# A change to a kernel

A Trainium2 kernel in raw Bass. Each change is traced through the code before it is run; then its result is given, and at the end why.

## The inputs

From the reference program:

~~~python
kernel_name = 'mk_hybrid_d1_jaxref_r4_0144c8'
~~~

The reference program's inputs, by name, type and shape:

~~~text
L0_attn_a_x: float32 [8, 1024, 256]
L0_attn_a_W_qkv: float32 [768, 256]
L0_attn_a_b_qkv: float32 [768]
L0_attn_a_W_o: float32 [256, 256]
L0_attn_a_b_o: float32 [256]
L0_attn_b_W_qkv: float32 [256, 768]
L0_attn_b_W_out: float32 [256, 256]
L0_attn_b_b_out: float32 [256]
L0_ffn_w_gate: float32 [704, 256]
L0_ffn_w_up: float32 [704, 256]
L0_ffn_w_down: float32 [256, 704]
~~~

## The kernel

This version passes the check below. Parts that the changes do not touch are left out, as marked.

~~~python
from contextlib import ExitStack
import numpy as np
import concourse.bass as bass
from concourse import mybir
F32 = mybir.dt.float32
BF16 = mybir.dt.bfloat16
ALU = mybir.AluOpType
ACT = mybir.ActivationFunctionType
AX = mybir.AxisListType
P = 128
BATCH, T, D = 8, 1024, 256
H, DH = 16, 16
F = 704
BLK = 16
TOK = BATCH * T
NT = TOK // P
DC = D // P
QT = T // P
HQ = 4
# ... lines 20 to 22 left out
SCALE = DH ** -0.5
NEG = -1e30
WINDOW, STRIDE = 128, 64
F_CHUNKS = [(0, 128), (128, 128), (256, 128), (384, 128), (512, 96), (608, 96)]
WROWS = 88
# ... lines 28 to 31 left out
UP = float(2 ** 22)
TIE_DOWN = 1.0 - 2.0 ** -23
class Tile:
    def __init__(self, pair, u):
        self.t = pair * 2 + u
        self.half = pair
        self.p = u
# ... lines 39 to 52 left out
def need(eng, sem, value):
    if isinstance(value, int) and value <= 0:
        return
    eng.wait_ge(sem, value)
# ... lines 57 to 62 left out
class Core:
    def __init__(self, nc, ctx):
        self.nc, self.ctx, self.named = nc, ctx, {}
    def sb(self, name, shape, dt=F32):
        return self.ctx.enter_context(self.nc.sbuf_tensor(name, shape, dt))
    def sem(self, name):
        if name not in self.named:
            self.named[name] = self.ctx.enter_context(self.nc.semaphore(name))
        return self.named[name]
    def zero_semaphores(self):
        nums = sorted(x.num for x in self.named.values())
        runs = [[nums[0], nums[0] + 1]]
        for n in nums[1:]:
            if n == runs[-1][1]:
                runs[-1][1] = n + 1
            else:
                runs.append([n, n + 1])
        with self.nc.Block() as block:
            @block.gpsimd
            def _(pool):
                for first, end in runs:
                    pool.sem_clear(range(first, end))
    def sems(self, name, n=2):
        return [self.sem(f"{name}{i}") for i in range(n)]
def blocks(ap):
# ... lines 88 to 212 stand in the diff
    with ExitStack() as mem:
# ... lines 214 to 219 stand in the diff
        xT = sb("xT", [P, DC, A4, P])
        vs = sb("vs", [P, NG, A4, HQ * DH])
        part = [sb(f"part{j}_", [P, NCH, W], BF16) for j in range(3)]
        rest = sb("rest", [P, NCH, W])
        if rope:
            tab = sb("tab", [P, 2, T], n=1)[0]
            turned = sb("turned", [P, NCH, W])
            prod = sb("prod", [P, 2, 4, W], n=1)[0]
        ps_xT = bank[:, 0:2, :].rearrange("p c (a t) -> p c a t", t=P)
        ps_qk = bank[:, 2:6, :]
        ps_v = bank[:, 6:8, :].rearrange("p b (a n) -> p (b a) n", a=2)
        s = {k: core.sem(f"{name[0]}_{k}") for k in (
# ... lines 232 to 237 left out
        x_v = x_dram.rearrange("(u a p) d -> u p a d", a=A4, p=P)
        v_v = v_dram.rearrange("b g p (c a) n -> b c p g a n", a=A4)
        if rope:
            parts_v = parts_dram.rearrange("j (q p e) (u t) -> j u q p e t", p=P, e=2, t=W)
        else:
            parts_v = parts_dram.rearrange("j (q e p) (u t) -> j u q p e t", p=P, e=2, t=W)
        with nc.Block() as block:
            @block.sync
            def _(sp):
                if rope:
                    sp.dma_start(tab[:, :, :], rope_dram.rearrange("p (w t) -> p w t", w=2)).then_inc(s["tab_loaded"], 16)
                def step(at):
# ... lines 250 to 255 stand in the diff
                        for q in range(2):
                            for j in range(3):
                                sp.wait_ge(s[f"part{j}_ready"], k.t * NCH + 2 * q + 2)
# ... lines 259 to 264 stand in the diff
                        sp.wait_ge(part_stored[j][q], 32 * (NU // 2))
            @block.gpsimd
# ... lines 267 to 272 stand in the diff
                        need(pool, part_stored[2][c.p], c.half * 32)
                    nc.gpsimd.tensor_tensor(part[2][c.p][:, i, :], rest[c.p][:, i, :], part[1][c.p][:, i, :],
                                            ALU.subtract).then_inc(s["part2_ready"], 1)
                def even(m, i):
                    pool.wait_ge(s["prod_ready"], m.t * 4 + 2 * i + 1)
                    need(pool, s["rest_ready"], (m.t - 2) * NCH + 2 * i + 1)
                    nc.gpsimd.tensor_tensor(turned[m.p][:, 2 * i, :], prod[:, i, 0, :], prod[:, i, 1, :],
                                            ALU.subtract).then_inc(s["even_ready"], 1)
                def step(at):
                    k, m, c = at(NORM), at(MUL), at(CUT)
                    if k:
                        pool.wait_ge(s["var_ready"], k.t + 1)
                        nc.gpsimd.tensor_tensor(rstd[k.p][:, :], var[k.p][:, :], half[:, :],
                                                ALU.pow).then_inc(s["rstd_ready"], 1)
                    if c:
                        for i in range(2 if rope else 4):
                            last_part(c, i)
                    if rope and m:
                        even(m, 0)
                    if rope and c:
                        for i in (2, 3):
                            last_part(c, i)
                    if rope and m:
                        even(m, 1)
                in_line(NU, STORE, step)
            @block.vector
            def _(dve):
                def stats(k):
# ... lines 301 to 307 left out
                    nc.vector.tensor_scalar(var[k.p][:, :], mv[k.p][:, :, 1], EPS, None,
                                            ALU.add).then_inc(s["var_ready"], 1)
                def make_shift(k):
                    dve.wait_ge(s["rstd_ready"], k.t + 1)
                    nc.vector.scalar_tensor_tensor(shift[k.p][:, :], mv[k.p][:, :, 0], -1.0, rstd[k.p][:, :],
                                                   ALU.mult, ALU.mult).then_inc(s["shift_ready"], 1)
                def cut(c, i):
                    dve.wait_ge(s["part0_ready"], c.t * NCH + i + 1)
                    need(dve, s["part2_ready"], (c.t - 2) * NCH + i + 1)
                    if rope:
                        nc.vector.tensor_tensor(rest[c.p][:, i, :], turned[c.p][:, i, :], part[0][c.p][:, i, :],
                                                ALU.subtract).then_inc(s["rest_ready"], 1)
                    else:
                        nc.vector.scalar_tensor_tensor(rest[c.p][:, i, :], ps_qk[:, i, :], bias_col[:, i:i + 1],
                                                       part[0][c.p][:, i, :], ALU.add,
                                                       ALU.subtract).then_inc(s["rest_ready"], 1)
                def products(m, i):
# ... lines 325 to 329 left out
                    nc.vector.tensor_tensor(prod[:, i, 1, :], ps_qk[:, 2 * i + 1, :], sin,
                                            ALU.mult).then_inc(s["prod_ready"], 1)
                    nc.vector.tensor_tensor(prod[:, i, 2, :], ps_qk[:, 2 * i, :], sin, ALU.mult)
                    nc.vector.tensor_tensor(prod[:, i, 3, :], ps_qk[:, 2 * i + 1, :], cos,
                                            ALU.mult).then_inc(s["prod_ready"], 1)
                def odd(m, i):
                    dve.wait_ge(s["prod_ready"], m.t * 4 + 2 * i + 2)
                    need(dve, s["part0_ready"], (m.t - 2) * NCH + 2 * i + 2)
                    nc.vector.tensor_tensor(turned[m.p][:, 2 * i + 1, :], prod[:, i, 2, :], prod[:, i, 3, :],
                                            ALU.add).then_inc(s["odd_ready"], 1)
                def add_bias(m):
                    dve.wait_ge(s["v_done"], m.t + 1)
                    need(dve, v_stored[m.p], m.half * 16)
                    nc.vector.tensor_tensor(
                        vs[m.p][:, :, :, :].rearrange("p g a n -> p a g n"), ps_v.rearrange("p a (g n) -> p a g n", g=NG),
                        bias_v[:, :].rearrange("p (g n) -> p g n", g=NG).unsqueeze(1).to_broadcast(
                            [P, A4, NG, HQ * DH]), ALU.add).then_inc(s["v_ready"], 1)
                def step(at):
                    k, m, c, done = at(NORM), at(MUL), at(CUT), at(STORE)
                    if not rope:
# ... lines 350 to 353 left out
                        if c:
                            cut(c, 0)
                        if k:
                            make_shift(k)
# ... lines 358 to 363 stand in the diff
                    if c:
                        cut(c, 0)
                        cut(c, 1)
                    if k:
# ... lines 368 to 372 left out
                        cut(c, 2)
                        cut(c, 3)
                    if m:
                        products(m, 1)
# ... lines 377 to 383 stand in the diff
                    if i == 0:
                        need(act, part_stored[0][c.p], c.half * 32)
                    if rope:
                        act.wait_ge(s[("even_ready", "odd_ready")[i % 2]], c.t * 2 + i // 2 + 1)
                        nc.scalar.activation(part[0][c.p][:, i, :], turned[c.p][:, i, :],
                                             ACT.Copy).then_inc(s["part0_ready"], 1)
                    else:
                        act.wait_ge(s["qk_done"], c.t * NCH + i + 1)
                        nc.scalar.activation(part[0][c.p][:, i, :], ps_qk[:, i, :], ACT.Identity,
                                             bias=bias_col[:, i:i + 1]).then_inc(s["part0_ready"], 1)
                def next_part(c, i):
# ... lines 395 to 397 left out
                    nc.scalar.activation(part[1][c.p][:, i, :], rest[c.p][:, i, :],
                                         ACT.Copy).then_inc(s["part1_ready"], 1)
                def normalise(k, a):
# ... lines 401 to 403 left out
                    ins = nc.scalar.activation(xn[k.p][:, a, :], xin[k.p][:, a, :], ACT.Identity,
                                               bias=shift[k.p][:, a:a + 1], scale=rstd[k.p][:, a:a + 1])
                    if a == A4 - 1:
                        ins.then_inc(s["xn_ready"], 1)
                def step(at):
                    k, t, c, done = at(NORM), at(TURN), at(CUT), at(STORE)
                    if rope and done:
                        act.wait_ge(s["v_done"], done.t + 1)
                        need(act, v_stored[done.p], done.half * 16)
                        nc.scalar.activation(vs[done.p][:, :, :, :].rearrange("p g a n -> p a g n"),
                                             ps_v.rearrange("p a (g n) -> p a g n", g=NG), ACT.Copy).then_inc(s["v_ready"], 1)
# ... lines 415 to 434 left out
                    if t:
                        act.wait_ge(s["xT_turned"], t.t + 1)
                        need(act, s["v_done"], t.t - 1)
                        nc.scalar.activation(xT[t.p][:, :, :, :], ps_xT, ACT.Copy).then_inc(s["xT_copied"], 1)
                    if c and rope:
# ... lines 440 to 446 stand in the diff
                    m, t = at(MUL), at(TURN)
                    if m:
                        pe.wait_ge(s["xT_copied"], m.t + 1)
                        for i in range(NCH):
# ... lines 451 to 454 left out
                            for c in range(DC):
                                ins = nc.tensor.matmul(ps_qk[:, i, :], w_sb[:, c, i * P:(i + 1) * P],
                                                       xT[m.p][:, c, :, :].rearrange("p a t -> p (a t)"),
                                                       start=(c == 0), stop=(c == DC - 1))
                            ins.then_inc(s["qk_done"], 1)
                    if t:
                        pe.wait_ge(s["xn_ready"], t.t + 1)
                        need(pe, s["xT_copied"], t.t)
                        for c in range(DC):
                            for a in range(A4):
                                ins = nc.tensor.transpose(ps_xT[:, c, a, :], xn[t.p][:, a, c * P:(c + 1) * P],
                                                          ident[:, :])
                        ins.then_inc(s["xT_turned"], 1)
                    if m:
                        need(pe, s["v_ready"], m.t)
                        for a in range(A4):
                            for c in range(DC):
# ... lines 472 to 478 stand in the diff
        units += [((h,), q, 0, (q + 1) * P, False) for h in range(HQ)]
    for q in range(4, QT):
        units += [((h,), q, 0, 4 * P, False) for h in range(HQ)]
        rest = (q - 3) * P
# ... lines 483 to 498 left out
LAST_EXP = {kc: max(i for i, u in enumerate(EXP_UNITS) if u[0:2] == kc) for kc in {u[0:2] for u in EXP_UNITS}}
BANKS = 3
PROBS = 4
# ... lines 502 to 517 left out
        key, cost, _, eater, eat = streams[n][heads[n]]
# ... lines 519 to 526 left out
def dense_order():
    maxs, exps, pvs = [], [], []
    for i, (heads, q, k0, kw, _) in enumerate(MAX_UNITS):
        cols = len(heads) * kw
# ... lines 531 to 534 left out
    for i, (k, c, heads, _, w) in enumerate(EXP_UNITS):
        cols = len(heads) * w
        after = [("exp", i - BANKS)] if i >= BANKS else ["rows"]
# ... lines 538 to 540 left out
    for (k, c), i in sorted(LAST_EXP.items()):
        cols = (c + 1) * 4 * P - max(k * P, c * 4 * P)
        pvs.append((("pv", k, c), 1.67 * cols + 20, [("exp", i)], None, 0))
    return weave([exps, maxs, pvs], {"rows": 3000}, 220, 300)
def attend_stage(nc, core, bank, name, parts_dram, v_dram, o_dram, rden_dram, ident, ident_b, mask):
    with ExitStack() as mem:
        def sb(nm, shape, dt=F32, n=2):
            return [mem.enter_context(nc.sbuf_tensor(f"{name}_{nm}{i}", shape, dt)) for i in range(n)]
# ... lines 549 to 555 left out
        rows = sb("rows", [HQ * QT, 3, P], BF16)
        left = sb("left", [HQ * QT, P])[0]
# ... lines 558 to 580 left out
        with nc.Block() as block:
# ... lines 582 to 635 left out
            def _(pool):
                for r in range(RING):
                    nc.gpsimd.memset(ks[r][KROWS:P, :, :], 1.0).then_inc(s["ones_set"], 1)
                pool.wait_ge(s["ones_set"], RING)
                for r in range(2):
                    nc.gpsimd.memset(vq[r][:, :, DH:2 * DH, :], 1.0).then_inc(s["ones_set"], 1)
                nc.gpsimd.memset(spare[:, :], 0.0).then_inc(s["ones_set"], 1)
                pool.wait_ge(s["ones_set"], RING + 3)
                def group(b, g, more):
                    n = b * NG + g
                    for k in range(QT):
                        if not (isinstance(b, int) and n == 0 and k < 2):
                            pool.wait_ge(s["diag_cleared"], upto(b, g, QT, k - 1))
                        pool.wait_ge(s["exp_done"], upto(b, g, N_EXP, LAST_EXP[k, k // 4] + 1))
                        nc.gpsimd.tensor_tensor(spare[:, k % 2:k % 2 + 1], spare[:, 2:3], spare[:, 2:3], ALU.add)
                        d = prob[k % PROBS][:, :, 0:P]
                        nc.gpsimd.affine_select(out=d, in_=d, compare_op=ALU.is_ge, fill=0.0, base=0,
                                                pattern=[[0, HQ], [1, P]], channel_multiplier=-1
                                                ).then_inc(s["diag_cleared"], 1)
                batches(pool, group)
            @block.vector
            def _(dve):
                def maxima(b, g):
                    n, p = b * NG + g, g % 2
                    for i, (heads, q, k0, kw, second) in enumerate(MAX_UNITS):
                        src = ps_m[i % BANKS][:, 0:len(heads) * kw].rearrange("p (h k) -> p h k", k=kw)
                        dst = (nmax2[p][:, heads[0]:heads[-1] + 1, q - 4] if second
# ... lines 663 to 669 left out
                    src = ps_m[i % BANKS][0:HQ * QT, 0:P]
# ... lines 671 to 688 left out
            def _(act):
                def group(b, g, more):
                    n = b * NG + g
                    for i, (k, c, heads, q0, w) in enumerate(EXP_UNITS):
                        if EXP_UNITS[i - 1][0] != k and not (isinstance(b, int) and n == 0 and k < PROBS):
                            act.wait_ge(s["pv_done"], upto(b, g, QT, k - PROBS + 1))
                        act.wait_ge(s["exp_scores"], upto(b, g, N_EXP, i + 1))
                        src = ps_e[i % BANKS][:, 0:len(heads) * w].rearrange("p (h t) -> p h t", t=w)
                        dst = prob[k % PROBS][:, heads[0]:heads[-1] + 1, q0:q0 + w]
                        nc.scalar.activation(dst, src, ACT.Exp, scale=SCALE).then_inc(s["exp_done"], 1)
                    act.wait_ge(s["pv_done"], (n + 1) * QT)
                    if not (isinstance(b, int) and n < 2):
                        act.wait_ge(o_stored[g % 2], (b * 2 + g // 2) * 16)
                    nc.scalar.activation(o_sb[g % 2][:, :], ps_o.rearrange("p c t -> p (c t)"),
                                         ACT.Copy).then_inc(s["o_copied"], 1)
                batches(act, group)
# ... lines 705 to 783 left out
FAR = NGLOB - 4
# ... lines 785 to 787 left out
def sparse_order():
    maxs, exps, pvs = [], [], []
    for i, u in enumerate(NEAR_MAX):
        cols = 2 * u[3] if u else 6 * HQ * FAR
# ... lines 792 to 798 left out
    for i, (k, h, *w) in enumerate(NEAR_EXP):
        last[k] = i
        cols = 2 * w[0] if w else 4 * P
        after = [("exp", i - 2)] if i > 1 else ["rows"]
# ... lines 803 to 811 left out
def attend_sparse_stage(nc, core, bank, name, parts_dram, v_dram, o_dram, rden_dram, ident, ident_b,
                        masks_dram, own_dram):
    with ExitStack() as mem:
        def sb(nm, shape, dt=F32, n=2):
            return [mem.enter_context(nc.sbuf_tensor(f"{name}_{nm}{i}", shape, dt)) for i in range(n)]
# ... lines 817 to 831 left out
        rows = sb("rows", [HQ * QT, 3, P], BF16)
        left = sb("left", [HQ * QT, P], n=1)[0]
# ... lines 834 to 1194 left out
def feed_stage(nc, core, bank, name, o_dram, rden_dram, x_dram, x1_dram, out_dram, wo_sb, brow, pick, ident,
               wgT, wuT, wdT):
    with ExitStack() as mem:
        def sb(nm, shape, dt=F32, n=2):
            return [mem.enter_context(nc.sbuf_tensor(f"{name}_{nm}{i}", shape, dt)) for i in range(n)]
# ... lines 1200 to 1236 left out
        with nc.Block() as block:
            @block.sync
            def _(sp):
                sp.dma_start(den[:, :], sums_of(o_dram, BATCH - 1)).then_inc(s["den_loaded"], 16)
                def step(at):
                    if (k := at(LOAD)):
                        if isinstance(k.t, int) and k.t == 3:
                            sp.wait_ge(s["rden_ready"], 1)
                            sp.dma_start(by_tile(rden_dram, BATCH - 1), den[:, :]).then_inc(s["rden_stored"], 16)
                        if isinstance(k.t, int) and k.t == 7:
                            sp.wait_ge(s["rden_stored"], 16)
                        need(sp, s["on_ready"], k.t - 1)
                        for c in range(DC):
                            heads = slice(c * H // DC, (c + 1) * H // DC)
                            sp.dma_start(onum[k.p][:, c, :], o_h[heads, 0:DH, tokens(k)]).then_inc(o_loaded[k.p], 16)
                            sp.dma_start(rden[k.p][:, c, :], rden_dram[heads, tokens(k)].unsqueeze(1).to_broadcast(
                                [H // DC, DH, P])).then_inc(o_loaded[k.p], 16)
                        need(sp, s["x1_ready"], k.t - 1)
                        sp.dma_start(xin[k.p][:, :], tiled(x_dram)[k.t]).then_inc(x_loaded[k.p], 16)
                    if (k := at(X1_STORE)):
                        sp.wait_ge(s["x1_ready"], k.t + 1)
                        sp.dma_start(tiled(x1_dram)[k.t], x1[k.p][:, :]).then_inc(x1_stored[k.p], 16)
                    if (k := at(X1_LOAD)):
                        sp.wait_ge(x1_stored[k.p], (k.half + 1) * 16)
                        need(sp, s["x2_ready"], k.t - 1)
                        sp.dma_start(x1_back[k.p][:, :], tiled(x1_dram)[k.t]).then_inc(x1_loaded[k.p], 16)
                    if (k := at(STORE)):
                        sp.wait_ge(s["x2_ready"], k.t + 1)
                        sp.dma_start(tiled(out_dram)[k.t], x2[k.p][:, :]).then_inc(x2_stored[k.p], 16)
                pipeline(sp, NT, STORE, step)
                for p in range(2):
                    sp.wait_ge(x2_stored[p], 16 * (NT // 2))
            @block.gpsimd
            def _(pool):
                nc.gpsimd.memset(mhalf[:, :], -0.5).then_inc(s["const_ready"], 1)
                pool.wait_ge(s["const_ready"], 1)
                def scaled_back(kind, dst, k):
                    pool.wait_ge(s[f"{kind}_scaled"], k.t * 2 + 2)
                    need(pool, s[f"{kind}q_turned"], k.t - 1)
                    nc.gpsimd.tensor_tensor(blocks(dst), blocks(q[kind, "v2"][:, :]), spread(q[kind, "s22"][:, :]),
                                            ALU.mult).then_inc(s[f"{kind}q_ready"], 1)
                def step(at):
                    if (k := at(TURN_X)):
                        scaled_back("x", xq[k.p][:, :], k)
                    if (k := at(PROJ)):
                        pool.wait_ge(s["var_ready"], k.t + 1)
                        nc.gpsimd.tensor_tensor(rstd[k.p][:, :], var[k.p][:, :], mhalf[:, :],
                                                ALU.pow).then_inc(s["rstd_ready"], 1)
                    if (k := at(QUANT_H)):
                        scaled_back("h", hq[k.p][:, :], k)
                pipeline(pool, NT, STORE, step)
            @block.vector
            def _(dve):
                def b(kind, nm):
                    return q[kind, nm][:, :]
                def block_amax(kind, src):
                    nc.vector.tensor_reduce(b(kind, "amax"), blocks(src), AX.X, ALU.max,
                                            apply_absolute_value=True).then_inc(s[f"{kind}_steps"], 1)
# ... lines 1295 to 1297 left out
                    nc.vector.tensor_scalar(b(kind, "s22"), b(kind, "amax"), UP / 6.0, 1e-12 * UP, ALU.mult,
                                            ALU.max).then_inc(s[f"{kind}_steps"], 1)
# ... lines 1300 to 1304 left out
                    nc.vector.scalar_tensor_tensor(blocks(b(kind, "v2")), blocks(src), TIE_DOWN,
                                                   spread(b(kind, "rinv")), ALU.mult,
                                                   ALU.mult).then_inc(s[f"{kind}_scaled"], 1)
                def round_up(kind, t):
                    dve.wait_ge(s[f"{kind}_mag"], t + 1)
                    nc.vector.scalar_tensor_tensor(b(kind, "sum"), b(kind, "mag"), 1.0, b(kind, "v2"), ALU.max,
                                                   ALU.add).then_inc(s[f"{kind}_steps"], 1)
                def round_off(kind, t):
                    dve.wait_ge(s[f"{kind}_steps"], t * 4 + 4)
                    nc.vector.scalar_tensor_tensor(b(kind, "v2"), b(kind, "mag"), 1.0, b(kind, "sum"), ALU.max,
                                                   ALU.subtract, reverse1=True).then_inc(s[f"{kind}_scaled"], 1)
# ... lines 1316 to 1380 left out
            def _(act):
                def step(at):
# ... lines 1383 to 1387 left out
                    if (k := at(QUANT_H)):
                        act.wait_ge(s["h_scaled"], k.t * 2 + 1)
                        nc.scalar.activation(q["h", "mag"][:, :], q["h", "v2"][:, :], ACT.Abs,
                                             scale=UP).then_inc(s["h_mag"], 1)
                    if (k := at(PROJ)):
                        act.wait_ge(s["shift_ready"], k.t + 1)
                        need(act, s["x_scaled"], k.t * 2 - 3)
                        nc.scalar.activation(xn[k.p][:, :], x1[k.p][:, :], ACT.Identity, bias=shift[k.p][:, :],
                                             scale=rstd[k.p][:, :]).then_inc(s["xn_ready"], 1)
# ... lines 1397 to 1401 left out
                    if (k := at(SCALE_X)):
                        act.wait_ge(s["x_scaled"], k.t * 2 + 1)
                        nc.scalar.activation(q["x", "mag"][:, :], q["x", "v2"][:, :], ACT.Abs,
                                             scale=UP).then_inc(s["x_mag"], 1)
                    if (k := at(TURN_H)):
                        act.wait_ge(s["hq_turned"], k.t + 1)
                        need(act, s["down_done"], k.t - 1)
                        nc.scalar.activation(hT[k.p][:, 0:4, :], ps_h[:, 0:4, :], ACT.Copy).then_inc(s["hq_copied"], 1)
                        nc.scalar.activation(hT[k.p][0:96, 4:6, :], ps_h[0:96, 4:6, :],
                                             ACT.Copy).then_inc(s["hq_copied"], 1)
                pipeline(act, NT, STORE, step)
            @block.tensor
            def _(pe):
# ... lines 1415 to 1421 left out
                def step(at):
                    if (k := at(UP_)):
                        pe.wait_ge(s["xq_copied"], k.t + 1)
                        need(pe, s["silu_ready"], k.t)
                        wide(ps_g, wgT, k).then_inc(s["gate_done"], 1)
# ... lines 1427 to 1436 left out
                    if (k := at(UP_)):
                        need(pe, s["h_ready"], k.t)
                        wide(ps_u, wuT, k).then_inc(s["up_done"], 1)
# ... lines 1440 to 1452 left out
                    if (k := at(DOWN)):
# ... lines 1454 to 1459 left out
                        for c, (c0, cw) in enumerate(F_CHUNKS):
                            ins = nc.tensor.matmul(ps_y, hT[k.p][0:cw, c, :], wdT[0:cw, c, :], start=(c == 0),
                                                   stop=(c == len(F_CHUNKS) - 1))
                        ins.then_inc(s["down_done"], 1)
                pipeline(pe, NT, STORE, step)
def build(nc, x, A_w, A_b, A_bcol, A_wo, A_bo, B_w, B_wo, B_bo, w_gate, w_up, w_down, ident_d, identb_d, mask_d,
          rope_d, smasks_d, own_d, out):
    def dram(name, shape, dt=F32):
        return nc.dram_tensor(name, shape, dt).ap()
    parts = [dram(f"parts_{l}", (3, 2 * D, TOK), BF16) for l in "AB"]
# ... lines 1470 to 1472 left out
    x1 = [dram(f"x1_{l}", (TOK, D)) for l in "AB"]
    x_mid = dram("x_mid", (TOK, D))
    xf, outf = x.rearrange("b t d -> (b t) d"), out.rearrange("b t d -> (b t) d")
    with ExitStack() as ctx:
        core = Core(nc, ctx)
        bank = ctx.enter_context(nc.psum_tensor("bank", [P, 8, 512], F32))
        ident, ident_b = core.sb("ident", [P, P]), core.sb("ident_b", [P, P], BF16)
        mask_sb = core.sb("mask_sb", [P, P], BF16)
        w_sb, wo_sb, bo_sb = ([core.sb(f"{n}{l}", sh) for l in "AB"]
                              for n, sh in (("w_sb", [P, DC, 3 * D]), ("wo_sb", [P, DC, D]), ("bo_sb", [P, D])))
# ... lines 1483 to 1504 stand in the diff
                attend_sparse_stage(nc, core, bank, f"a{nm}", parts[i], v[i], o[i], rden[i], ident, ident_b,
                                    smasks_d, own_d)
            feed_stage(nc, core, bank, f"f{nm}", o[i], rden[i], src, x1[i], dst, wo_sb[i], brow[i], pick,
                       ident, wgT, wuT, wdT)
# ... lines 1509 to 1517 left out
    return np.eye(P, dtype=np.float32), mask, rope
def kernel(**inputs):
# ... lines 1520 to 1524 left out
    ident, mask, rope = constants()
# ... lines 1526 to 1549 left out
~~~

## The check

Each version is built for the chip and then run in the instruction-level simulator with its race detector on. The run must end, and the outputs must be finite and agree with the reference within bounds. A version can fail by a data race, a semaphore race, a deadlock, NaN or inf, wrong values, a read of memory that it has not written, or a refusal by the build. The simulator fills memory that was never written with NaN and refuses most reads of bytes that still belong to an earlier tile.

## Change 1, to the kernel above

~~~diff
--- before.py
+++ after.py
@@ -88,125 +88,134 @@
     return ap.rearrange("p (b k) -> p b k", k=BLK)
 def spread(ap):
     return ap.unsqueeze(2).to_broadcast([ap.shape[0], ap.shape[1], BLK])
-def weight_stage(nc, core, bank, const_loads, w_gate, w_up, w_down, ident, wgT, wuT, wdT, bo_sb, brow, pick):
-    with ExitStack() as mem:
+class Weights:
+    def __init__(self, nc, core, mem, bank, first_loads, later_loads, w_gate, w_up, w_down, ident, wgT, wuT, wdT,
+                 bo_sb, brow, pick):
         def sb(name, shape, dt=F32):
             return mem.enter_context(nc.sbuf_tensor(name, shape, dt))
-        rows = {"g": WROWS, "u": WROWS, "d": P}
+        self.nc, self.bank, self.ident, self.bo_sb, self.brow, self.pick = nc, bank, ident, bo_sb, brow, pick
+        self.first_loads, self.later_loads = first_loads, later_loads
+        self.sources = (("g", w_gate, 8), ("u", w_up, 8), ("d", w_down, 2))
+        self.rows = rows = {"g": WROWS, "u": WROWS, "d": P}
         cols = {"g": 8 * D, "u": 8 * D, "d": 2 * F}
-        w, v2, mag, sum_ = ({k: sb(f"{nm}_{k}", [rows[k], cols[k]]) for k in "gud"} for nm in ("w", "wv2", "wm", "ws"))
-        amax, s22, rinv = ({k: sb(f"{nm}_{k}", [rows[k], cols[k] // BLK]) for k in "gud"}
-                           for nm in ("wa", "wsc", "wr"))
-        loaded = {k: core.sem(f"w_loaded_{k}") for k in "gud"}
-        consts = core.sem("consts_loaded")
-        steps = {k: core.sem(f"w_steps_{k}") for k in "gud"}
-        mag_made = core.sem("w_mag_made")
-        quantised = {k: core.sem(f"w_quantised_{k}") for k in "gud"}
-        turned = core.sem("w_turned")
-        copied = core.sem("w_copied")
-        cleared = core.sem("w_rows_cleared")
-        bias_steps = core.sem("w_bias_steps")
-        whole = [sb(f"bias_bf{j}", [P, D], BF16) for j in range(2)]
-        left = sb("bias_left", [P, D])
-        turns = []
-        for k, dst in (("g", wgT), ("u", wuT)):
-            for a in range(8):
+        self.w, self.v2 = ({k: sb(f"{nm}_{k}", [rows[k], cols[k]]) for k in "gud"} for nm in ("w", "wv2"))
+        mag, sum_ = sb("wm", [P, 8 * D]), sb("ws", [P, 8 * D])
+        self.mag, self.sum = ({k: x[0:rows[k], 0:cols[k]] for k in "gud"} for x in (mag, sum_))
+        self.amax, self.s22, self.rinv = ({k: sb(f"{nm}_{k}", [rows[k], cols[k] // BLK]) for k in "gud"}
+                                          for nm in ("wa", "wsc", "wr"))
+        self.whole = [sb(f"bias_bf{j}", [P, D], BF16) for j in range(2)]
+        self.left = sb("bias_left", [P, D])
+        self.first, self.consts = core.sem("first_loaded"), core.sem("consts_loaded")
+        self.loaded = {k: core.sem(f"w_loaded_{k}") for k in "gud"}
+        self.steps = {k: core.sem(f"w_steps_{k}") for k in "gud"}
+        self.quantised = {k: core.sem(f"w_quantised_{k}") for k in "gud"}
+        self.mag_made, self.turned, self.copied = core.sem("w_mag_made"), core.sem("w_turned"), core.sem("w_copied")
+        self.cleared, self.bias_steps = core.sem("w_rows_cleared"), core.sem("w_bias_steps")
+        self.turns = []
+        for k, out in (("g", wgT), ("u", wuT)):
+            for i in range(8):
                 for c in range(DC):
-                    turns.append((k, a * D + c * P, P, dst[:, c, a * WROWS:(a + 1) * WROWS]))
-        for a in range(2):
+                    self.turns.append((k, i * D + c * P, P, out[:, c, i * WROWS:(i + 1) * WROWS]))
+        for i in range(2):
             for c, (c0, cw) in enumerate(F_CHUNKS):
-                turns.append(("d", a * F + c0, cw, wdT[0:cw, c, a * P:(a + 1) * P]))
-        with nc.Block() as block:
-            @block.sync
-            def _(sp):
-                for k, src, parts in (("g", w_gate, 8), ("u", w_up, 8), ("d", w_down, 2)):
-                    sp.dma_start(w[k][:, :].rearrange("p (a k) -> p a k", a=parts),
-                                 src.rearrange("(a p) k -> p a k", p=rows[k])).then_inc(loaded[k], 16)
-                for dst, src in const_loads:
-                    sp.dma_start(dst, src).then_inc(consts, 16)
-                sp.wait_ge(consts, 16 * len(const_loads))
-            @block.scalar
-            def _(act):
-                for i, k in enumerate("gud"):
-                    act.wait_ge(steps[k], 4)
-                    nc.scalar.activation(mag[k][:, :], v2[k][:, :], ACT.Abs, scale=UP).then_inc(mag_made, 1)
-                for i, (k, c0, cw, dst) in enumerate(turns):
-                    act.wait_ge(turned, i + 1)
-                    src = bank[0:cw, i % 8, 0:rows[k]]
-                    nc.scalar.activation(dst, src, ACT.Copy).then_inc(copied, 1)
-            def scaled_back(eng, k):
-                eng.tensor_tensor(blocks(w[k][:, :]), blocks(v2[k][:, :]), spread(s22[k][:, :]),
-                                  ALU.mult).then_inc(quantised[k], 1)
-            @block.gpsimd
-            def _(pool):
-                for row in brow:
-                    nc.gpsimd.memset(row[:, :], 0.0).then_inc(cleared, 1)
-                nc.gpsimd.memset(pick[:, :], 0.0).then_inc(cleared, 1)
-                pool.wait_ge(cleared, 3)
-                for j in range(3):
-                    nc.gpsimd.memset(pick[32 * j:32 * j + 1, :], 1.0).then_inc(cleared, 1)
-                pool.wait_ge(cleared, 6)
-                for k in "gu":
-                    pool.wait_ge(steps[k], 6)
-                    scaled_back(nc.gpsimd, k)
-            @block.vector
-            def _(dve):
-                def scale(k):
-                    dve.wait_ge(loaded[k], 16)
-                    nc.vector.tensor_reduce(amax[k][:, :], blocks(w[k][:, :]), AX.X, ALU.max,
-                                            apply_absolute_value=True).then_inc(steps[k], 1)
-                    dve.wait_ge(steps[k], 1)
-                    nc.vector.tensor_scalar(s22[k][:, :], amax[k][:, :], UP / 6.0, 1e-12 * UP, ALU.mult,
-                                            ALU.max).then_inc(steps[k], 1)
-                    dve.wait_ge(steps[k], 2)
-                    nc.vector.reciprocal(rinv[k][:, :], s22[k][:, :]).then_inc(steps[k], 1)
-                    dve.wait_ge(steps[k], 3)
-                    nc.vector.scalar_tensor_tensor(blocks(v2[k][:, :]), blocks(w[k][:, :]), TIE_DOWN,
-                                                   spread(rinv[k][:, :]), ALU.mult, ALU.mult).then_inc(steps[k], 1)
-                def round_to_grid(k):
-                    dve.wait_ge(mag_made, "gud".index(k) + 1)
-                    nc.vector.scalar_tensor_tensor(sum_[k][:, :], mag[k][:, :], 1.0, v2[k][:, :], ALU.max,
-                                                   ALU.add).then_inc(steps[k], 1)
-                    dve.wait_ge(steps[k], 5)
-                    nc.vector.scalar_tensor_tensor(v2[k][:, :], mag[k][:, :], 1.0, sum_[k][:, :], ALU.max,
-                                                   ALU.subtract, reverse1=True).then_inc(steps[k], 1)
-                scale("g")
-                scale("u")
-                round_to_grid("g")
-                scale("d")
-                round_to_grid("u")
-                round_to_grid("d")
-                dve.wait_ge(steps["d"], 6)
-                scaled_back(nc.vector, "d")
-                dve.wait_ge(consts, 16 * len(const_loads))
-                dve.wait_ge(cleared, 6)
-                for l in range(2):
-                    nc.vector.tensor_copy(brow[l][0:1, :], bo_sb[l][0:1, :])
-                    nc.vector.tensor_copy(whole[0][:, :], bo_sb[l][:, :]).then_inc(bias_steps, 1)
-                    dve.wait_ge(bias_steps, l * 4 + 1)
-                    nc.vector.tensor_tensor(left[:, :], bo_sb[l][:, :], whole[0][:, :],
-                                            ALU.subtract).then_inc(bias_steps, 1)
-                    dve.wait_ge(bias_steps, l * 4 + 2)
-                    nc.vector.tensor_copy(brow[l][32:33, :], left[32:33, :])
-                    nc.vector.tensor_copy(whole[1][:, :], left[:, :]).then_inc(bias_steps, 1)
-                    dve.wait_ge(bias_steps, l * 4 + 3)
-                    nc.vector.tensor_tensor(brow[l][64:65, :], left[64:65, :], whole[1][64:65, :],
-                                            ALU.subtract).then_inc(bias_steps, 1)
-                    dve.wait_ge(bias_steps, l * 4 + 4)
-            @block.tensor
-            def _(pe):
-                pe.wait_ge(consts, 16 * len(const_loads))
-                for i, (k, c0, cw, dst) in enumerate(turns):
-                    pe.wait_ge(quantised[k], 1)
-                    if i >= 8:
-                        pe.wait_ge(copied, i - 7)
-                    r = rows[k]
-                    nc.tensor.transpose(bank[0:cw, i % 8, 0:r], w[k][:, c0:c0 + cw],
-                                        ident[0:r, 0:r]).then_inc(turned, 1)
+                self.turns.append(("d", i * F + c0, cw, wdT[0:cw, c, i * P:(i + 1) * P]))
+    def turn_slot(self, i):
+        return self.bank[:, i % 8 // 4, i % 4 * P:(i % 4 + 1) * P]
+    def load_first(self, sp):
+        for dst, src in self.first_loads:
+            sp.dma_start(dst, src).then_inc(self.first, 16)
+    def load_later(self, sp):
+        for k, src, parts in self.sources:
+            sp.dma_start(self.w[k][:, :].rearrange("p (a k) -> p a k", a=parts),
+                         src.rearrange("(a p) k -> p a k", p=self.rows[k])).then_inc(self.loaded[k], 16)
+        for dst, src in self.later_loads:
+            sp.dma_start(dst, src).then_inc(self.consts, 16)
+    def wait_first(self, eng):
+        eng.wait_ge(self.first, 16 * len(self.first_loads))
+    def wait_later(self, eng):
+        eng.wait_ge(self.consts, 16 * len(self.later_loads))
+    def clear_rows(self, pool):
+        nc = self.nc
+        for row in self.brow:
+            nc.gpsimd.memset(row[:, :], 0.0).then_inc(self.cleared, 1)
+        nc.gpsimd.memset(self.pick[:, :], 0.0).then_inc(self.cleared, 1)
+        pool.wait_ge(self.cleared, 3)
+        for j in range(3):
+            nc.gpsimd.memset(self.pick[32 * j:32 * j + 1, :], 1.0).then_inc(self.cleared, 1)
+        pool.wait_ge(self.cleared, 6)
+    def on_vector(self, dve, t):
+        nc = self.nc
+        if t in (1, 3, 7):
+            k = {1: "g", 3: "u", 7: "d"}[t]
+            dve.wait_ge(self.loaded[k], 16)
+            nc.vector.tensor_reduce(self.amax[k][:, :], blocks(self.w[k][:, :]), AX.X, ALU.max,
+                                    apply_absolute_value=True).then_inc(self.steps[k], 1)
+            dve.wait_ge(self.steps[k], 1)
+            nc.vector.tensor_scalar(self.s22[k][:, :], self.amax[k][:, :], UP / 6.0, 1e-12 * UP, ALU.mult,
+                                    ALU.max).then_inc(self.steps[k], 1)
+            dve.wait_ge(self.steps[k], 2)
+            nc.vector.reciprocal(self.rinv[k][:, :], self.s22[k][:, :]).then_inc(self.steps[k], 1)
+        if t in (2, 4, 8):
+            k = {2: "g", 4: "u", 8: "d"}[t]
+            dve.wait_ge(self.steps[k], 3)
+            nc.vector.scalar_tensor_tensor(blocks(self.v2[k][:, :]), blocks(self.w[k][:, :]), TIE_DOWN,
+                                           spread(self.rinv[k][:, :]), ALU.mult, ALU.mult).then_inc(self.steps[k], 1)
+        if t in (5, 9, 12):
+            k = {5: "g", 9: "u", 12: "d"}[t]
+            dve.wait_ge(self.mag_made, "gud".index(k) + 1)
+            nc.vector.scalar_tensor_tensor(self.sum[k], self.mag[k], 1.0, self.v2[k][:, :], ALU.max,
+                                           ALU.add).then_inc(self.steps[k], 1)
+        if t in (6, 10, 13):
+            k = {6: "g", 10: "u", 13: "d"}[t]
+            dve.wait_ge(self.steps[k], 5)
+            nc.vector.scalar_tensor_tensor(self.v2[k][:, :], self.mag[k], 1.0, self.sum[k], ALU.max,
+                                           ALU.subtract, reverse1=True).then_inc(self.steps[k], 1)
+        if t in (11, 14, 15):
+            k = {11: "g", 14: "u", 15: "d"}[t]
+            dve.wait_ge(self.steps[k], 6)
+            nc.vector.tensor_tensor(blocks(self.w[k][:, :]), blocks(self.v2[k][:, :]), spread(self.s22[k][:, :]),
+                                    ALU.mult).then_inc(self.quantised[k], 1)
+    def bias_rows(self, dve):
+        nc, brow, bo_sb, left, whole, steps = self.nc, self.brow, self.bo_sb, self.left, self.whole, self.bias_steps
+        self.wait_later(dve)
+        dve.wait_ge(self.cleared, 6)
+        for l in range(2):
+            nc.vector.tensor_copy(brow[l][0:1, :], bo_sb[l][0:1, :])
+            nc.vector.tensor_copy(whole[0][:, :], bo_sb[l][:, :]).then_inc(steps, 1)
+            dve.wait_ge(steps, l * 4 + 1)
+            nc.vector.tensor_tensor(left[:, :], bo_sb[l][:, :], whole[0][:, :], ALU.subtract).then_inc(steps, 1)
+            dve.wait_ge(steps, l * 4 + 2)
+            nc.vector.tensor_copy(brow[l][32:33, :], left[32:33, :])
+            nc.vector.tensor_copy(whole[1][:, :], left[:, :]).then_inc(steps, 1)
+            dve.wait_ge(steps, l * 4 + 3)
+            nc.vector.tensor_tensor(brow[l][64:65, :], left[64:65, :], whole[1][64:65, :],
+                                    ALU.subtract).then_inc(steps, 1)
+            dve.wait_ge(steps, l * 4 + 4)
+    def on_scalar(self, act, t):
+        if t in (3, 7, 11):
+            i = (3, 7, 11).index(t)
+            k = "gud"[i]
+            act.wait_ge(self.steps[k], 4)
+            if i:
+                act.wait_ge(self.steps["gud"[i - 1]], 6)
+            self.nc.scalar.activation(self.mag[k], self.v2[k][:, :], ACT.Abs, scale=UP).then_inc(self.mag_made, 1)
+    def turn(self, pe):
+        for i, (k, c0, cw, _) in enumerate(self.turns):
+            pe.wait_ge(self.quantised[k], 1)
+            if i >= 8:
+                pe.wait_ge(self.copied, i - 7)
+            r = self.rows[k]
+            self.nc.tensor.transpose(self.turn_slot(i)[0:cw, 0:r], self.w[k][:, c0:c0 + cw],
+                                     self.ident[0:r, 0:r]).then_inc(self.turned, 1)
+    def copy_turned(self, act):
+        for i, (k, _, cw, dst) in enumerate(self.turns):
+            act.wait_ge(self.turned, i + 1)
+            self.nc.scalar.activation(dst, self.turn_slot(i)[0:cw, 0:self.rows[k]], ACT.Copy).then_inc(self.copied, 1)
 def in_line(count, last_lag, step):
     for s in range(count + last_lag):
         step(lambda lag, s=s: Tile((s - lag) // 2, (s - lag) % 2) if 0 <= s - lag < count else None)
-def project_stage(nc, core, bank, name, x_dram, w_sb, bias_col, bias_v, rope_dram, ident, parts_dram, v_dram):
+def project_stage(nc, core, bank, name, x_dram, w_sb, bias_col, bias_v, rope_dram, ident, parts_dram, v_dram,
+                  weights=None):
     A4, W, NCH = 4, 4 * P, 4
     NU = TOK // W
     rope = rope_dram is not None
@@ -214,6 +223,7 @@
         def sb(nm, shape, dt=F32, n=2):
             return [mem.enter_context(nc.sbuf_tensor(f"{name}_{nm}{i}", shape, dt)) for i in range(n)]
         xin, xn = sb("xin", [P, A4, D]), sb("xn", [P, A4, D])
+        extra = Weights(nc, core, mem, bank, *weights) if weights else None
         st, mv = sb("st", [P, A4, 6]), sb("mv", [P, A4, 2])
         var, rstd, shift = sb("var", [P, A4]), sb("rstd", [P, A4]), sb("shift", [P, A4])
         half = sb("mhalf", [P, A4], n=1)[0]
@@ -250,6 +260,10 @@
                     if (k := at(LOAD)):
                         need(sp, s["xn_ready"], k.t - 1)
                         sp.dma_start(xin[k.p][:, :, :], x_v[k.t]).then_inc(x_loaded[k.p], 16)
+                        if extra and k.t == 0:
+                            extra.load_first(sp)
+                        if extra and k.t == 1:
+                            extra.load_later(sp)
                     if (k := at(STORE)):
                         sp.wait_ge(s["v_ready"], k.t + 1)
                         sp.dma_start(v_v[k.t // 2, k.t % 2], vs[k.p][:, :, :, :]).then_inc(v_stored[k.p], 16)
@@ -259,6 +273,8 @@
                                 sp.dma_start(parts_v[j, k.t, q],
                                              part[j][k.p][:, 2 * q:2 * q + 2, :]).then_inc(part_stored[j][k.p], 16)
                 in_line(NU, STORE, step)
+                if extra:
+                    extra.wait_later(sp)
                 for q in range(2):
                     sp.wait_ge(v_stored[q], 16 * (NU // 2))
                     for j in range(3):
@@ -267,6 +283,8 @@
             def _(pool):
                 nc.gpsimd.memset(half[:, :], -0.5).then_inc(s["const_ready"], 1)
                 pool.wait_ge(s["const_ready"], 1)
+                if extra:
+                    extra.clear_rows(pool)
                 def last_part(c, i):
                     pool.wait_ge(s["part1_ready"], c.t * NCH + i + 1)
                     if i == 0:
@@ -358,6 +376,8 @@
                         if c:
                             for i in range(1, NCH):
                                 cut(c, i)
+                        if extra and k:
+                            extra.on_vector(dve, k.t)
                         return
                     if k:
                         stats(k)
@@ -377,7 +397,11 @@
                         odd(m, 1)
                 if rope:
                     dve.wait_ge(s["tab_loaded"], 16)
+                if extra:
+                    extra.wait_first(dve)
                 in_line(NU, STORE, step)
+                if extra:
+                    extra.bias_rows(dve)
             @block.scalar
             def _(act):
                 def first_part(c, i):
@@ -440,7 +464,13 @@
                         next_part(c, 2)
                     if c:
                         next_part(c, 3)
+                    if extra and k:
+                        extra.on_scalar(act, k.t)
+                if extra:
+                    extra.wait_first(act)
                 in_line(NU, STORE, step)
+                if extra:
+                    extra.copy_turned(act)
             @block.tensor
             def _(pe):
                 def step(at):
@@ -472,7 +502,11 @@
                                 ins = nc.tensor.matmul(ps_v[:, a, :], xT[m.p][:, c, a, :], w_sb[:, c, 2 * D:3 * D],
                                                        start=(c == 0), stop=(c == DC - 1))
                         ins.then_inc(s["v_done"], 1)
+                if extra:
+                    extra.wait_first(pe)
                 in_line(NU, STORE, step)
+                if extra:
+                    extra.turn(pe)
 def max_units():
     units = [((0, 1, 2, 3), 0, 0, P, False), ((0, 1), 1, 0, 2 * P, False), ((2, 3), 1, 0, 2 * P, False)]
     for q in (2, 3):
@@ -1483,22 +1517,22 @@
         b_v, b_col = core.sb("b_v", [P, D]), core.sb("b_col", [P, 4])
         wgT, wuT = core.sb("wgT", [P, DC, F]), core.sb("wuT", [P, DC, F])
         wdT = core.sb("wdT", [P, len(F_CHUNKS), D])
-        loads = [(ident[:, :], ident_d), (ident_b[:, :], identb_d),
-                 (mask_sb[:, :], mask_d),
-                 (b_v[:, :], A_b[2 * D:3 * D].partition_broadcast(P)),
-                 (b_col[:, :], A_bcol)]
-        for i, (w, wo, bo) in enumerate(((A_w, A_wo, A_bo), (B_w, B_wo, B_bo))):
-            loads += [(w_sb[i][:, :, :], w.rearrange("(c p) n -> p c n", p=P)),
-                      (wo_sb[i][:, :, :], wo.rearrange("(c p) n -> p c n", p=P)),
+        first = [(ident[:, :], ident_d), (w_sb[0][:, :, :], A_w.rearrange("(c p) n -> p c n", p=P)),
+                 (b_col[:, :], A_bcol), (b_v[:, :], A_b[2 * D:3 * D].partition_broadcast(P))]
+        later = [(ident_b[:, :], identb_d), (mask_sb[:, :], mask_d),
+                 (w_sb[1][:, :, :], B_w.rearrange("(c p) n -> p c n", p=P))]
+        for i, (wo, bo) in enumerate(((A_wo, A_bo), (B_wo, B_bo))):
+            later += [(wo_sb[i][:, :, :], wo.rearrange("(c p) n -> p c n", p=P)),
                       (bo_sb[i][:, :], bo.partition_broadcast(P))]
         brow, pick = [core.sb(f"bias_row{l}", [P, D], BF16) for l in "AB"], core.sb("bias_pick", [P, P], BF16)
-        weight_stage(nc, core, bank, loads, w_gate, w_up, w_down, ident, wgT, wuT, wdT, bo_sb, brow, pick)
+        weights = (first, later, w_gate, w_up, w_down, ident, wgT, wuT, wdT, bo_sb, brow, pick)
         for i, (src, dst) in enumerate(((xf, x_mid), (x_mid, outf))):
             nm = "AB"[i]
             if i:
                 core.zero_semaphores()
             project_stage(nc, core, bank, f"p{nm}", src, w_sb[i], b_col if i == 0 else None,
-                          b_v if i == 0 else None, None if i == 0 else rope_d, ident, parts[i], v[i])
+                          b_v if i == 0 else None, None if i == 0 else rope_d, ident, parts[i], v[i],
+                          weights if i == 0 else None)
             if i == 0:
                 attend_stage(nc, core, bank, f"a{nm}", parts[i], v[i], o[i], rden[i], ident, ident_b, mask_sb)
             else:
~~~

### Trace

1. The hunks, in order.
 - `weight_stage` becomes class `Weights`. `mag` and `sum_` become shared buffers `wm` and `ws`. `turn_slot` maps transposes to banks 0 and 1, four 128-column slots each. Loads split into `first` and `later`. The g and u scale-back moves from Pool to Vector.
 - `project_stage` gains `weights`, and allocates `extra` in `mem`.
 - SP: `load_first` at k.t 0, `load_later` at k.t 1, `wait_later` after `in_line`.
 - Pool: `clear_rows`.
 - Vector: `on_vector(dve, k.t)` in the non-rope branch, `wait_first`, `bias_rows`.
 - Scalar: `on_scalar`, `wait_first`, `copy_turned`.
 - PE: `wait_first`, `turn`.
 - `build`: the constants are divided into two lists, and layer A gets `weights`.

2. Space. Per partition the weights take w 8192+8192+5632 = 22016 B, v2 the same, `wm`+`ws` 16384 B, three scale sets 4128 B, bias pieces 2048 B: 66592 B. Project takes xin/xn 16384, xT 8192, vs 8192 (NG = 4), parts 24576, rest 16384: about 74 KB. Persistent tensors add about 39 KB. The total of about 180 KB is well under the roughly 208 KiB usable.

3. Are the constants loaded before their readers? `first` has 4 DMAs, so `wait_first` wants 64, and all 4 increments are needed to reach it. PE waits for it before using `ident` and `w_sb[0]`, Scalar before `bias_col`, Vector before `bias_v`. SP issues them at LOAD 0, where `need(sp, s["xn_ready"], -1)` does not block. No circular wait arises.

4. `later` has 3 + 4 = 7 DMAs, 112. SP waits for 112 before its block ends, and `bias_rows` waits for it before reading `bo_sb`. Its list still covers `ident_b`, `mask_sb`, `w_sb[1]` and both `wo_sb`. Nothing from the old list is lost.

5. Vector schedule. NU = 8192/512 = 16, so k.t runs 0 to 15 and every key up to 15 is met. For g: t=1 raises steps to 3 after `loaded`; t=2 makes v2, steps 4; Scalar at 3 waits 4 and makes mag; Vector at 5 waits `mag_made` 1, steps 5; t=6 gives 6; t=11 scales back. For u: 3, 4, Scalar 7, Vector 9, 10, 14. For d: 7, 8, Scalar 11, Vector 12, 13, 15.

6. Can these waits lock? Scalar at 7 needs steps u 4 (Vector t=4) and steps g 6 (Vector t=6), both from earlier Vector steps. Scalar at 11 needs steps d 4 (t=8) and steps u 6 (t=10). Vector at 9 and 12 needs Scalar's 7 and 11. Each wait points to an earlier pipeline unit.

7. Shared `wm`: u's mag could overwrite g's while Vector still reads it. The line `act.wait_ge(self.steps["gud"[i - 1]], 6)` puts the write after the last g read; d follows u likewise. Shared `ws`: u's sum at t=9 waits `mag_made` 2, which follows steps g 6, the completion of the read of `sum`. At t=12 `mag_made` 3 follows steps u 6. Both buffers are ordered by completion, not by issue.

8. In-place `w` at t=11: its earlier reader incremented steps to 4, and the wait for 6 lies beyond it. `s22` and `v2` are complete too. The tensor_tensor operands are SBUF fp32 starting at partition 0, legal on Vector.

9. Pool: `clear_rows` makes 2+1 increments, waits 3, then 3 more and waits 6; `bias_rows` waits `cleared` 6. The four-step `bias_steps` chain per layer is unchanged: 1 to 4, then 5 to 8.

10. PE's `turn` writes banks 0 and 1, which `ps_xT` also owns. Has Scalar finished copying the last xT? MUL of unit 15 ran `pe.wait_ge(s["xT_copied"], 16)`, so yes. Scalar and Vector may still read `ps_qk` in banks 2 to 5 or `ps_v` in 6 and 7, untouched by `turn`.

11. The slots themselves. Transpose i writes bank (i%8)//4, columns (i%4)*128 onward; widths are 88 or 128, so byte ranges do not overlap. Reuse: i=8 waits `copied` 1, so slot 0 has been read. By address the reuse is ordered.

12. By bank? The old `bank[0:cw, i % 8, ...]` gave one transpose per bank. Now i = 0..3 share bank 0. PE can issue 0 to 7 with no `copied` wait, since `quantised["g"]` comes from Vector t=11. Scalar reaches `copy_turned` and copies slot 0, then `copied` is 1. PE then starts transpose 8 into slot 0 of bank 0, while Scalar goes on to slot 1 of bank 0, needing only `turned` 2. Nothing orders that write against that read.

13. A middle trip: transpose 17 (bank 0, slot 1) waits `copied` 10, so copies 0 to 9 are done. The next copy, 10, is slot 2, also bank 0. The pattern holds for 3 of every 4 copies. The sequence has 32 + 12 = 44 transposes; the last, 43 (slot 3), waits 36, and copy 36 is slot 4, bank 1: different. Most earlier ones collide. For g and u cw is 128, so all four quadrants are shared by both engines.

14. The Trainium skill's PSUM page says a TensorE write and a ScalarE read of one bank × quadrant at once raises `PSUM_COLLISION`, disjoint columns included, and asks for guards by bank, not address. The waits here guard by address only. PE and Scalar are separate engines; `copied` i-7 leaves the next copy free.

15. `copy_turned` destinations: g and u write 88-column bands of `wgT`/`wuT`, d writes `wdT[0:cw]`; the readers are in a later block. Layer B gets `weights=None`, so `extra` is None everywhere there.

16. Weighing: space, load waits, Vector chain and shared buffers hold. The one fault is in the `turn`/`copy_turned` pair, PE writing a bank that Scalar reads, first at transpose 8 against copy 1. The overlap arises on the natural schedule and no wait excludes it. The forecast is a data race of the bank-conflict kind; the remaining doubt is whether the check judges accesses by bank or by bytes, since byte ranges are properly ordered.

Verdict before the run: it fails with a data race (chance of passing: 35 in 100).

### Result

The version failed with a data race.

~~~text
PsumBankConflict: PSUM bank conflict (core 0): Activation READ(bank) and the earlier PE WRITE(bank) both use PSUM bank 0, partitions 0-31, and nothing orders them: the earlier instruction is PE instruction #388 and engine Activation is only synchronized with PE instructions through #385.
Prior Instruction I-2123 :  PE Matmult wait:S[w_quantised_g]>=1 out=[dt.float32@bank_set+384:[[4096, 128], [1, 88]]] in=[dt.float32@ident_set:[[128, 88], [1, 88]], dt.float32@w_g_set+384:[[2048, 88], [1, 128]]] start_tensor_calc=True stop_tensor_calc=True is_transpose=True tile_size=(128, 128) tile_position=(0, 0)  update:S[w_turned]++1
Current Instruction I-1520 : ACT Activation wait:S[w_turned]>=1 out=[dt.float32@wgT_set:[[1408, 128], [1, 88]]] in=[dt.float32@bank_set:[[4096, 128], [1, 88]], 0, 1, 0] func=ActivationFunctionType.Copy  update:S[w_copied]++1
~~~

## Trying a fix

Step 12 found this fault. The message catches its first pair: the write at bank_set+384 is transpose 3, slot 3 of bank 0, against copy 0, whose `w_turned` >= 1 orders Activation only through PE #385. Both the copy's wait and the reuse wait must cover a bank's four slots.

~~~diff
--- before.py
+++ after.py
@@ -204,5 +204,5 @@
             pe.wait_ge(self.quantised[k], 1)
             if i >= 8:
-                pe.wait_ge(self.copied, i - 7)
+                pe.wait_ge(self.copied, i // 4 * 4 - 4)
             r = self.rows[k]
             self.nc.tensor.transpose(self.turn_slot(i)[0:cw, 0:r], self.w[k][:, c0:c0 + cw],
@@ -210,5 +210,5 @@
     def copy_turned(self, act):
         for i, (k, _, cw, dst) in enumerate(self.turns):
-            act.wait_ge(self.turned, i + 1)
+            act.wait_ge(self.turned, i // 4 * 4 + 4)
             self.nc.scalar.activation(dst, self.turn_slot(i)[0:cw, 0:self.rows[k]], ACT.Copy).then_inc(self.copied, 1)
 def in_line(count, last_lag, step):
~~~

Copies 0 to 3 wait for four transposes, and transposes 8 to 11 wait for four copies, so each bank has one engine at a time. The 44 turns make eleven whole groups, so the last copies ask for 44 and the last transposes for copied 36; no wait is out of reach, and banks alternate without a cycle. No space is added. The remaining risk is a fault elsewhere in the new weight code that this one hid. Chance of passing: 88 in 100.

The patched version passed the check.

The pass confirms that ordering PE and Scalar by whole banks is enough, and that no second fault in the weight code stops the check; it was not run on a chip. The patch cures the fault and keeps four slots per bank. It gives up the overlap of copies and transposes within one bank; PE may still fill one bank while Scalar drains the other. The run does not test the two waits apart. "The message catches its first pair" is false: transposes 1 and 2 were already unordered against copy 0. "Step 12 found this fault" holds only for the kind of fault: step 12 named transpose 8 against copy 1, not the message's pair, transpose 3 against copy 0.

## Why change 1 failed

The deciding rule is in the message and in the Trainium skill's PSUM page: accesses of two engines to one bank × quadrant must be ordered, whatever the columns.

Before the change, `bank[0:cw, i % 8, 0:r]` gave each transpose a bank of its own, so `turned` at i + 1 and `copied` at i - 7 guarded the whole bank. The change kept these counts while four transposes came to share a bank.

A chip would be harmed when the accesses overlap: the page reports `PSUM_COLLISION` and mostly wrong data for colliding readers (not run here).

The trace in hindsight. The trace reached the kind of fault: step 12 put i = 0..3 in bank 0 and noted that PE can issue 0 to 7 with no `copied` wait, and step 14 supplied the bank rule.

Step 16 is false in "first at transpose 8 against copy 1". Transposes 1 to 3 already conflict with copy 0. Step 12 held the needed facts but followed only the slot reuse. A repair of the reuse wait alone would have left those first writes unordered; the patched version changes the copy's wait as well.

The recounts hold: 66592 B of weights, 64 and 112 for the load waits, 44 transposes, copy 10 beside transpose 17, copy 36 in bank 1. NG = 4 in step 2 rests on a left-out line.

The failing run settles step 16's doubt: for two engines in PSUM, the check judges by bank and partitions, not by bytes.

To carry over. When a change packs several PE outputs into one PSUM bank that another engine drains piece by piece, check each read against every later PE write to that bank in the same quadrants, starting with the writes issued before the first reuse wait, not only against writes to the same columns.
